# Saved first-layer weight splits: one two-part SBUF tensor with hi and lo views, its DRAM copy, and the store, reload and final wait around it

A Trainium2 kernel in raw Bass, reviewed for correctness before it was run.

## The reference

~~~python
import numpy as np
import jax
import jax.numpy as jnp
def _softmax(x, axis=-1):
    return jax.nn.softmax(x, axis=axis)
def _gelu(x):
    return jax.nn.gelu(x, approximate=True)
def _silu(x):
    return jax.nn.silu(x)
def _sigmoid(x):
    return jax.nn.sigmoid(x)
def _layernorm(x, axis=-1, eps=1e-05):
    m = jnp.mean(x, axis=axis, keepdims=True)
    v = jnp.var(x, axis=axis, keepdims=True)
    return (x - m) / jnp.sqrt(v + eps)
def _scatter_add(tgt, idx, src, axis=0):
    return tgt.at[idx].add(src)
def _segment_sum(src, seg, n):
    return jax.ops.segment_sum(src, seg, n)
kernel_name = 'mk_cond_seq_d2_seqx_r4_622d43'
def setup_inputs(seed: int=0):
    np.random.seed(seed)
    _w = jnp.asarray
    def _rec_inputs():
        import jax
        import jax.numpy as jnp
        _rk = jax.random.key(seed)
        x = 0.5 + 0.2887 * jax.random.normal(jax.random.fold_in(_rk, 1), (8, 256, 512), jnp.float32)
        _lenS = 256 - jax.random.randint(jax.random.fold_in(_rk, 7), (8,), 0, max(1, 256 // 4) + 1, jnp.int32)
        _lenS2 = 256 - jax.random.randint(jax.random.fold_in(_rk, 8), (8,), 0, max(1, 256 // 4) + 1, jnp.int32)
        itok_B_17_1546 = jax.random.randint(jax.random.fold_in(_rk, 12), (8,), 17, 1547, jnp.int32)
        itok_B_1_2 = jax.random.randint(jax.random.fold_in(_rk, 13), (8,), 1, 3, jnp.int32)
        return (x, itok_B_17_1546, itok_B_1_2, _lenS)
    x, itok_B_17_1546, itok_B_1_2, _lenS = _rec_inputs()
    def _L0_cond_setup():
        import jax, jax.numpy as jnp
        import numpy as np
        B, T, V = (8, 128, 512)
        H = 4 * V
        key = jax.random.key(seed)
        ks = jax.random.split(key, 16)
        s = lambda n: 1.0 / np.sqrt(n)
        inp = {'x': jax.random.uniform(ks[0], (B, T, V), dtype=jnp.float32), 'lens': jax.random.randint(ks[1], (B,), 1, T, dtype=jnp.int64), 'target_codes': jax.random.randint(ks[2], (B,), 0, V, dtype=jnp.int64), 'Wq': jax.random.normal(ks[3], (V, V), jnp.float32) * s(V), 'Wk': jax.random.normal(ks[4], (V, V), jnp.float32) * s(V), 'Wv': jax.random.normal(ks[5], (V, V), jnp.float32) * s(V), 'Wp': jax.random.normal(ks[6], (V, V), jnp.float32) * s(V), 'bp': jnp.zeros((V,), jnp.float32), 'cW1': jax.random.normal(ks[7], (V, H), jnp.float32) * s(V), 'cb1': jnp.zeros((H,), jnp.float32), 'cW2': jax.random.normal(ks[8], (H, V), jnp.float32) * s(H), 'cb2': jnp.zeros((V,), jnp.float32), 'mW1': jax.random.normal(ks[9], (2 * V, H), jnp.float32) * s(2 * V), 'mb1': jnp.zeros((H,), jnp.float32), 'mW2': jax.random.normal(ks[10], (H, V), jnp.float32) * s(H), 'mb2': jnp.zeros((V,), jnp.float32)}
        return inp
    _L0_cond_all = _L0_cond_setup()
    _L0_cond_in = {k: v for k, v in _L0_cond_all.items() if k in ('Wq', 'Wk', 'Wv', 'Wp', 'bp', 'cW1', 'cb1', 'cW2', 'cb2', 'mW1', 'mb1', 'mW2', 'mb2')}
    del _L0_cond_all
    def _L1_cond_setup():
        import jax, jax.numpy as jnp
        import numpy as np
        B, S, H = (8, 512, 512)
        BN = 256
        E = 3
        LN_EPS = 1e-05
        key = jax.random.key(seed)
        ks = jax.random.split(key, 8)
        stream = jax.random.randint(ks[0], (B,), 0, E, dtype=jnp.int32)
        hidden_states = jax.random.normal(ks[1], (B, S, H), dtype=jnp.float32)
        W_down = jax.random.normal(ks[2], (E, H, BN), dtype=jnp.float32) * 0.02
        b_down = jnp.zeros((E, BN), dtype=jnp.float32)
        W_up = jax.random.normal(ks[3], (E, BN, H), dtype=jnp.float32) * 0.02
        b_up = jnp.zeros((E, H), dtype=jnp.float32)
        ln_w = jnp.ones((E, H), dtype=jnp.float32)
        ln_b = jnp.zeros((E, H), dtype=jnp.float32)
        return {'stream': stream, 'hidden_states': hidden_states, 'W_down': W_down, 'b_down': b_down, 'W_up': W_up, 'b_up': b_up, 'ln_w': ln_w, 'ln_b': ln_b}
    _L1_cond_all = _L1_cond_setup()
    _L1_cond_in = {k: v for k, v in _L1_cond_all.items() if k in ('W_down', 'b_down', 'W_up', 'b_up', 'ln_w', 'ln_b')}
    del _L1_cond_all
    return {'x': x, 'itok_B_17_1546': itok_B_17_1546, 'itok_B_1_2': itok_B_1_2, '_lenS': _lenS, 'L0_cond_Wq': _L0_cond_in['Wq'], 'L0_cond_Wk': _L0_cond_in['Wk'], 'L0_cond_Wv': _L0_cond_in['Wv'], 'L0_cond_Wp': _L0_cond_in['Wp'], 'L0_cond_bp': _L0_cond_in['bp'], 'L0_cond_cW1': _L0_cond_in['cW1'], 'L0_cond_cb1': _L0_cond_in['cb1'], 'L0_cond_cW2': _L0_cond_in['cW2'], 'L0_cond_cb2': _L0_cond_in['cb2'], 'L0_cond_mW1': _L0_cond_in['mW1'], 'L0_cond_mb1': _L0_cond_in['mb1'], 'L0_cond_mW2': _L0_cond_in['mW2'], 'L0_cond_mb2': _L0_cond_in['mb2'], 'L1_cond_W_down': _L1_cond_in['W_down'], 'L1_cond_b_down': _L1_cond_in['b_down'], 'L1_cond_W_up': _L1_cond_in['W_up'], 'L1_cond_b_up': _L1_cond_in['b_up'], 'L1_cond_ln_w': _L1_cond_in['ln_w'], 'L1_cond_ln_b': _L1_cond_in['ln_b']}
def reference(x, itok_B_17_1546, itok_B_1_2, _lenS, L0_cond_Wq, L0_cond_Wk, L0_cond_Wv, L0_cond_Wp, L0_cond_bp, L0_cond_cW1, L0_cond_cb1, L0_cond_cW2, L0_cond_cb2, L0_cond_mW1, L0_cond_mb1, L0_cond_mW2, L0_cond_mb2, L1_cond_W_down, L1_cond_b_down, L1_cond_W_up, L1_cond_b_up, L1_cond_ln_w, L1_cond_ln_b):
    import jax
    import jax.numpy as jnp
    def _L0_cond_ref(x, lens, target_codes, Wq, Wk, Wv, Wp, bp, cW1, cb1, cW2, cb2, mW1, mb1, mW2, mb2):
        import jax, jax.numpy as jnp
        import numpy as np
        B, T, V = (8, 128, 512)
        H = 4 * V
        scale = V ** (-0.5)
        q = x @ Wq
        k = x @ Wk
        v = x @ Wv
        attn = jnp.einsum('btd,bTd->btT', q, k) * scale
        attn = jax.nn.softmax(attn, axis=-1)
        attn_out = jnp.einsum('btT,bTd->btd', attn, v) @ Wp + bp
        target_embed = jax.nn.one_hot(target_codes, V, dtype=x.dtype)[:, None, :]
        cms_out = jax.nn.gelu(attn_out @ cW1 + cb1, approximate=False) @ cW2 + cb2
        cms_out = cms_out + target_embed
        concat = jnp.concatenate([attn_out, cms_out], axis=-1)
        modifier = jax.nn.gelu(concat @ mW1 + mb1, approximate=False) @ mW2 + mb2
        out = jnp.clip(x + cms_out + modifier, 0.0, 1.0)
        return out
    def _L1_cond_ref(stream, hidden_states, W_down, b_down, W_up, b_up, ln_w, ln_b):
        import jax, jax.numpy as jnp
        import numpy as np
        B, S, H = (8, 512, 512)
        BN = 256
        E = 3
        LN_EPS = 1e-05
        Wd = W_down[stream]
        bd = b_down[stream]
        Wu = W_up[stream]
        bu = b_up[stream]
        g = ln_w[stream]
        b = ln_b[stream]
        residual = hidden_states
        h = jnp.einsum('bsh,bhk->bsk', hidden_states, Wd) + bd[:, None, :]
        h = jax.nn.gelu(h, approximate=False)
        h = jnp.einsum('bsk,bkh->bsh', h, Wu) + bu[:, None, :]
        h = residual + h
        mean = jnp.mean(h, axis=-1, keepdims=True)
        var = jnp.mean(jnp.square(h - mean), axis=-1, keepdims=True)
        h = (h - mean) * jax.lax.rsqrt(var + LN_EPS)
        return h * g[:, None, :] + b[:, None, :]
    x = _L0_cond_ref(x, _lenS, itok_B_17_1546, L0_cond_Wq, L0_cond_Wk, L0_cond_Wv, L0_cond_Wp, L0_cond_bp, L0_cond_cW1, L0_cond_cb1, L0_cond_cW2, L0_cond_cb2, L0_cond_mW1, L0_cond_mb1, L0_cond_mW2, L0_cond_mb2)
    x = _L1_cond_ref(itok_B_1_2, x, L1_cond_W_down, L1_cond_b_down, L1_cond_W_up, L1_cond_b_up, L1_cond_ln_w, L1_cond_ln_b)
    return x
_drawn_inputs = setup_inputs
def setup_inputs(seed=0):
    import zlib
    import numpy as np
    out = dict(_drawn_inputs(seed))
    spreads = {'L0_cond_bp': (0.0, 0.1),
     'L0_cond_cb1': (0.0, 0.1),
     'L0_cond_cb2': (0.0, 0.1),
     'L0_cond_mb1': (0.0, 0.1),
     'L0_cond_mb2': (0.0, 0.1),
     'L1_cond_b_down': (0.0, 0.1),
     'L1_cond_b_up': (0.0, 0.1),
     'L1_cond_ln_w': (1.0, 0.2),
     'L1_cond_ln_b': (0.0, 0.1)}
    factors = {'L0_cond_Wq': 8.0, 'L0_cond_Wk': 8.0}
    for name, (base, spread) in spreads.items():
        noise = np.random.default_rng([zlib.crc32(name.encode()), seed]).standard_normal(out[name].shape)
        drawn = base * np.exp(spread * noise) if base else spread * noise
        out[name] = jnp.asarray(drawn.astype(out[name].dtype))
    for name, factor in factors.items():
        out[name] = (out[name] * factor).astype(out[name].dtype)
    return out
~~~

## The kernel before

This version read memory that it had not written, or went out of bounds:

~~~text
RuntimeError: Attempt to read data for sbuf tensor w1_both0_65 (id: 49) accessed memory that's potentially conflicting with
  - w1_hi0_61 (line 62, 
~~~

Parts that the change does not touch are left out, as marked.

~~~python
from contextlib import ExitStack
import concourse.bass as bass
from concourse import mybir
F32 = mybir.dt.float32
F32R = mybir.dt.float32r
I32 = mybir.dt.int32
ACT = mybir.ActivationFunctionType
ALU = mybir.AluOpType
AX_X = mybir.AxisListType.X
P = 128
LN_EPS = 1e-5
KB = 1024
def build(nc, x, codes, experts, Wq, Wk, Wv, Wp, bp, cW1, cb1, cW2, cb2, mW1, mb1, mW2, mb2,
          W_down, b_down, W_up, b_up, ln_w, ln_b, out):
    B, T, V = x.shape
    H = cW1.shape[1]
    E, _, BN = W_down.shape
    SEQ = 2
    TB = SEQ * T
    NB = B // SEQ
    NBAT = NB // 2
    KT = V // P
    TT = TB // P
    TS = T // P
    MT = BN // P
    SCALE = float(V) ** -0.5
    NQ = H // (2 * P)
    QB = 3 * NQ
    RB = 2 * NQ
    EW = KT * BN
    x_rows = x.rearrange("b t v -> (b t) v")
    out_rows = out.rearrange("b t v -> (b t) v")
    cw1 = cW1.rearrange("(k p) n -> p k n", p=P)
    mw1 = mW1.rearrange("(k p) n -> p k n", p=P)
    cw2 = cW2.rearrange("(c p) n -> p c n", p=P)
    mw2 = mW2.rearrange("(c p) n -> p c n", p=P)
    square = [w.rearrange("(k p) n -> p k n", p=P) for w in (Wq, Wk, Wv, Wp)]
    down_v = W_down.rearrange("e (k p) n -> p (e k) n", p=P)
    up_v = W_up.rearrange("e (k p) n -> p (e k) n", p=P)
    bdown_v = b_down.rearrange("e (m p) -> (e m) p", p=P)
    row_of = lambda a: a.rearrange("(o b) -> o b", o=1)
    ln_v = (ln_w, ln_b)
    bup_v = b_up.rearrange("e (k p) -> (e k) p", p=P)
    proj_hi = nc.dram_tensor("proj_hi", (P, 2, KT * V), F32, kind="Internal").ap()
    proj_lo = nc.dram_tensor("proj_lo", (P, 2, KT * V), F32, kind="Internal").ap()
    pre_d = nc.dram_tensor("pre_d", (NQ - 3, P, 4 * TB), F32, kind="Internal").ap()
    KEPT = tuple(range(2, NQ)) + tuple(range(2 * NQ, QB))
    w1_d = nc.dram_tensor("w1_d", (len(KEPT), P, 2, 7 * 2 * P), F32, kind="Internal").ap()
    xt_d = nc.dram_tensor("xt_d", (2, P, KT * TB), F32, kind="Internal").ap()
    BIAS = ((bp, V), (cb1, H), (cb2, V), (mb1, H), (mb2, V))
    offs, at_row = [], 0
    for _, n in BIAS:
        offs.append(at_row)
        at_row += n // P
    NROW = at_row
    BP, CB1, CB2, MB1, MB2 = offs
    with ExitStack() as ctx:
        sb = lambda name, shape, dt=F32: ctx.enter_context(nc.sbuf_tensor(name, shape, dt))
        sem = lambda name: ctx.enter_context(nc.semaphore(name))
        arena = sb("arena", [P, 220 * 256])
        base = nc.sbuf_base - 220 * KB
        at = lambda name, off, shape, dt=F32: nc.alloc_sbuf_tensor_at(name, shape, dt, offset=base + off)
        X0, Y0, W1H, W1R, W2R, SB0, ACC0, R0, S0 = (k * KB for k in (0, 56, 112, 144, 152, 160, 184, 200, 216))
        ident = sb("ident", [P, P])
        bias = sb("bias", [P, NROW])
        bd_all = sb("bd_all", [P, B * MT])
        bu_all = sb("bu_all", [P, B * KT])
        BD, BU, NCOL = NROW, NROW + B * MT, NROW + B * (MT + KT)
        codes_i = sb("codes_i", [P, B], I32)
        codes_f = sb("codes_f", [P, B])
        feat_i = sb("feat_i", [P, KT], I32)
        feat_f = sb("feat_f", [P, KT])
        cb_all = sb("cb_all", [P, NB, KT, SEQ])
        exp_i = sb("exp_i", [1, B], I32)
        exp_n = sb("exp_n", [1, B])
        exp_f = sb("exp_f", [1, B])
        exp_id = sb("exp_id", [1, B], I32)
        mx = sb("mx", [P, TT])
        nmx = sb("nmx", [P, TT])
        rsum = sb("rsum", [P, TT])
        rinv = sb("rinv", [P, TT])
        stat = sb("stat", [P, TT, 6])
        mv = sb("mv", [P, TT, 2])
        veps = sb("veps", [P, TT])
        rstd = sb("rstd", [P, TT])
        mhalf = sb("mhalf", [P, TT])
        ssum = sb("ssum", [P, 2 * TT])
        nmean = sb("nmean", [P, 2 * TT])
        ssq = sb("ssq", [P, 2 * TT])
        warm = sb("warm", [P, 1])
        ta_hi = at("ta_hi", X0, [P, 7, 2, TB], F32R)
        ta_lo = at("ta_lo", X0 + 28 * KB, [P, 7, 2, TB], F32R)
        tc_hi = at("tc_hi", Y0, [P, 7, 2, TB], F32R)
        tc_lo = at("tc_lo", Y0 + 28 * KB, [P, 7, 2, TB], F32R)
        hid_hi = [at(f"hid_hi{i}", o, [P, 2, 2, 2, TB], F32R) for i, o in enumerate((Y0, X0))]
        hid_lo = [at(f"hid_lo{i}", o + 16 * KB, [P, 2, 2, 2, TB], F32R) for i, o in enumerate((Y0, X0))]
        w2_hi = [at(f"w2_hi{i}", o + 32 * KB, [P, 2, 2, V], F32R) for i, o in enumerate((Y0, X0))]
        w2_lo = [at(f"w2_lo{i}", o + 40 * KB, [P, 2, 2, V], F32R) for i, o in enumerate((Y0, X0))]
        w1_hi = [at(f"w1_hi{i}", W1H + o * KB, [P, 7, 2, P], F32R) for i, o in enumerate((18, 0))]
        w1_lo = [at(f"w1_lo{i}", W1H + (o + 7) * KB, [P, 7, 2, P], F32R) for i, o in enumerate((18, 0))]
        w1_both = [at(f"w1_both{i}", W1H + o * KB, [P, 2, 7 * 2 * P]) for i, o in enumerate((18, 0))]
        s_f = at("s_f", S0, [P, 4, 2, P])
        s_g = at("s_g", X0 + 52 * KB, [P, 4, 2, P])
        w1_raw = at("w1_raw", W1R, [P, 2, KT, 2 * P])
        w2_raw = at("w2_raw", W2R, [P, 2, 2, V])
        sbc = at("sbc", SB0, [P, 3, 4, TB])
        acc = at("acc", ACC0, [P, KT, 2 * TB])
        xf = at("xf", R0, [P, 2, KT, TB])
        xs = at("xs", W1H + 16 * KB, [P, 2, KT, TB])
        x_hi = at("x_hi", X0, [P, 2, KT, TB], F32R)
        x_lo = at("x_lo", X0 + 16 * KB, [P, 2, KT, TB], F32R)
        y_hi = [at(f"y_hi{i}", o, [P, KT, TB], F32R) for i, o in enumerate((X0 + 32 * KB, Y0 + 32 * KB))]
        y_lo = [at(f"y_lo{i}", o, [P, KT, TB], F32R) for i, o in enumerate((X0 + 40 * KB, Y0 + 40 * KB))]
        probs = at("probs", X0 + 48 * KB, [P, 2, TT, T])
        aw_hi = [at(f"aw_hi{i}", Y0 + o * KB, [P, KT * V], F32R) for i, o in enumerate((0, 16))]
        aw_lo = [at(f"aw_lo{i}", Y0 + o * KB, [P, KT * V], F32R) for i, o in enumerate((8, 24))]
        pT_hi = [at(f"pT_hi{i}", o, [P, SEQ, TS * T], F32R) for i, o in enumerate((Y0 + 48 * KB, SB0))]
        pT_lo = [at(f"pT_lo{i}", o, [P, SEQ, TS * T], F32R) for i, o in enumerate((Y0 + 52 * KB, SB0 + 4 * KB))]
        vv_hi = [at(f"vv_hi{i}", o, [P, TT, V], F32R) for i, o in enumerate((W1H, SB0 + 8 * KB))]
        vv_lo = [at(f"vv_lo{i}", o, [P, TT, V], F32R) for i, o in enumerate((W1H + 8 * KB, SB0 + 16 * KB))]
        ao = at("ao", ACC0, [P, 2, KT, TB])
        x_raw = at("x_raw", W2R, [P, TT, V])
        sjunk = at("sjunk", X0 + 24 * KB, [P, 5, 2, V])
        t_f = at("t_f", W2R, [P, 2, 2, TB])
        wq_raw = at("wq_raw", W1R, [P, KT, V])
        wk_raw = at("wk_raw", Y0 + 32 * KB, [P, KT, V])
        wv_raw = at("wv_raw", ACC0, [P, KT, V])
        wp_raw = at("wp_raw", ACC0 + 8 * KB, [P, KT, V])
        wt_hi = [at(f"wt_hi{i}", X0 + 16 * i * KB, [P, KT, V], F32R) for i in range(3)]
        wt_lo = [at(f"wt_lo{i}", X0 + (16 * i + 8) * KB, [P, KT, V], F32R) for i in range(3)]
        wp_hi = at("wp_hi", SB0, [P, KT, V], F32R)
        wp_lo = at("wp_lo", SB0 + 8 * KB, [P, KT, V], F32R)
        bias_rows = at("bias_rows", SB0 + 16 * KB, [P, P])
        e_raw = [at(f"e_raw{k}", o, [P, 2, EW]) for k, o in enumerate((W1R, W2R, X0 + 48 * KB))]
        pair = lambda name, off, shape, size: (at(name + "h", off, shape, F32R), at(name + "l", off + size * KB, shape, F32R))
        e_at = {o: pair(f"e{k}", o, [P, SEQ, EW], 8) for k, o in enumerate((SB0, R0, Y0, Y0 + 16 * KB))}
        e_dn = [e_at[o] for o in (SB0, SB0, R0, SB0)]
        e_up = [e_at[o] for o in (R0, R0, Y0, Y0 + 16 * KB)]
        xp = [pair(f"xp{k}", o, [P, KT, TB], 8) for k, o in enumerate((W1H, Y0, Y0 + 32 * KB, W1H))]
        h3 = [pair(f"h3{k}", o, [P, MT, TB], 4) for k, o in enumerate((X0 + 48 * KB, X0 + 32 * KB, W1H + 16 * KB,
                                                                      SB0 + 16 * KB))]
        gel = [at(f"gel{k}", o, [P, MT, TB]) for k, o in enumerate((S0, X0 + 40 * KB, W1H + 24 * KB, S0))]
        ln_p = [at(f"ln_p{k}", o, [P, SEQ, 2, V]) for k, o in enumerate((W2R, Y0, Y0 + 48 * KB, X0))]
        def z_tile(pp, t):
            return acc[:, t, pp * TB:(pp + 1) * TB]
        ps = [ctx.enter_context(nc.psum_tensor(f"bank{i}", [P, 512], F32)) for i in range(8)]
        wq_in, wk_in, wv_in = ([sem(f"w{w}_in{t}") for t in range(KT)] for w in "qkv")
        wp_in, bias_in, codes_in, experts_in, bd_in = (sem(n) for n in (
            "wp_in", "bias_in", "codes_in", "experts_in", "bd_in"))
        split_out, x_in, xd_out, xr_in = sem("split_out"), sem("x_in"), sem("xd_out"), sem("xr_in")
        aw_in = [sem(f"aw_in{s}") for s in range(3)]
        bu_in, xf_done, xb_done = sem("bu_in"), sem("xf_done"), sem("xb_done")
# ... lines 153 to 165 left out
        wtr_hi, wp_h, fold_hi, y_h, v_h, pT_h, exp_done, w1_h1, w1_h2, w2_h, e_h, xp_h, h3_h, t_hi = (
            sem(n) for n in ("wtr_hi", "wp_h", "fold_hi", "y_h", "v_h", "pT_h", "exp_done", "w1_h1",
                             "w1_h2", "w2_h", "e_h", "xp_h", "h3_h", "t_hi"))
        wtr_lo, wp_l, fold_lo, x_l, y_l, v_l, pT_l, w1_l1, w1_l2, w2_l, e_l, xp_l, h3_l, t_lo = (
            sem(n) for n in ("wtr_lo", "wp_l", "fold_lo", "x_l", "y_l", "v_l", "pT_l", "w1_l1", "w1_l2", "w2_l",
                             "e_l", "xp_l", "h3_l", "t_lo"))
        s1_done, s2_done, s5_done, c11_done, c12_done, c22_done, c21_done = (sem(n) for n in (
# ... lines 173 to 187 left out
        quad = lambda b, i: QB * b + i
        is_kept = lambda b, i: b > 0 and i in KEPT
        split_no = lambda b, i: quad(b, i) - (sum(1 for j in KEPT if j < i) if b else 0)
        kept_same = lambda b, i: sum(1 for j in KEPT if j < i and j % 2 == i % 2) if b else 0
        w1_landed = lambda b, i, part=1: 16 * (QB // 2 * b + i // 2 + kept_same(b, i) + part)
        w1_stored = lambda i: 64 + 16 * sum(1 for j in KEPT if j <= i)
        has_l2 = lambda i: 0 <= i < QB and phase_of(i) != 1
        l2_of = lambda b, i: RB * b + (i if i < NQ else i - NQ)
        T_ORDER = ("B11", "B21", "T1", "B22", "T2", "T3", "T4")
        T_NO = {n: k for k, n in enumerate(T_ORDER)}
        W_NO = {n: k for k, n in enumerate(("A11", "A12", "S1", "S2", "A22", "S3", "S4"))}
        BANKS = ((4, 5, 3), (0, 1, 2))
        TR_BANK, Y_BANK, S_BANK, V_BANK = (0, 0, 0, 4), (4, 4, 4, 0), (0, 0, 0, 4), (4, 4, 0, 4)
        E_STAGE = ((0, 0, 0, 0, 0, 0, 0, 0), (0, 0, 1, 1, 2, 2, 0, 0))
        E_LANDS = ((1, 1, 2, 2, 3, 3, 4, 4), (5, 5, 1, 1, 1, 1, 6, 6))
        E_RANK = ((0, 1, 2, 3, 4, 5, 6, 7), (0, 1, 4, 5, 2, 3, 6, 7))
        TILE = {"11": (0, 0, 0), "12": (0, 1, 1), "22": (1, 1, 2), "21": (1, 0, 3)}
        def mm3(dst, w_h, w_l, a_h, a_l, start, stop, **kw):
            nc.tensor.matmul(dst, w_l, a_h, start=start, stop=False, **kw)
            nc.tensor.matmul(dst, w_h, a_h, start=False, stop=False, **kw)
            return nc.tensor.matmul(dst, w_h, a_l, start=False, stop=stop, **kw)
        raws = ((wq_raw, wq_in), (wk_raw, wk_in), (wv_raw, wv_in))
        T_SEQ = ((0, 0), (1, 0), (0, 1), (1, 1), (0, 2), (1, 2), (0, 3), (1, 3), (2, 0), (2, 1), (2, 2), (2, 3))
        def load_weight_tile(queue, i, d):
            dst, landed = raws[i]
            cols = slice(d * P, (d + 1) * P)
            queue.dma_start(dst[:, :, cols], square[i][:, :, cols]).then_inc(landed[d], 16)
        def pe_prologue(pe):
# ... lines 216 to 255 left out
            pe.wait_ge(fold_lo, KT)
            pe.wait_ge(bias_in, 16 * len(BIAS))
            pe.wait_ge(bd_in, 16 * B)
            pe.wait_ge(bu_in, 16 * B)
# ... lines 260 to 279 left out
        def pe_y(pe, n):
# ... lines 281 to 286 left out
            for k in range(KT):
# ... lines 288 to 290 left out
                for j in (2, 3, 0, 1) if n == 3 else range(KT):
# ... lines 292 to 297 left out
                    elif k == 0 and n == 3 and j < 2:
                        pe.wait_ge(h3_l, j + 1)
                    w = slice(k * V + j * P, k * V + (j + 1) * P)
                    last = mm3(ps[Y_BANK[n] + j][:, :], aw_hi[0][:, w], aw_lo[0][:, w], x_hi[:, i, k, :],
                               x_lo[:, i, k, :], k == 0, k == KT - 1)
                    if k == KT - 1:
                        last.then_inc(y_mm[j], 1)
        def pe_scores(pe, n):
            i = n % 2
            pe.wait_ge(y_l, 4 * n + 4)
            for t in range(TT):
# ... lines 309 to 313 left out
                elif n == 2:
                    pe.wait_ge(y_l, 12 + (2, 3, 0, 1).index(t) + 1)
                elif t < 2:
                    pe.wait_ge(h3_l, 2 + t + 1)
                else:
                    pe.wait_ge(z_cent, t + 1)
                seq = slice(t // TS * T, (t // TS + 1) * T)
                for k in range(KT):
                    last = mm3(ps[S_BANK[n] + t][:, 0:T], y_hi[i][:, k, t * P:(t + 1) * P],
# ... lines 323 to 399 left out
        def pe_down(pe, n, parts=(0, 1)):
# ... lines 401 to 403 left out
            for m in parts:
# ... lines 405 to 412 left out
                for s in range(SEQ):
                    pe.wait_ge(e_l, 8 * bb + E_RANK[bb][4 * pp + s] + 1)
                    for k in range(KT):
                        if m == 0:
                            pe.wait_ge(xp_l, 4 * n + k + 1)
                        w = slice(k * BN + m * P, k * BN + (m + 1) * P)
                        last = mm3(ps[b0 + m][:, s * T:(s + 1) * T], d_hi[:, s, w], d_lo[:, s, w],
                                   p_hi[:, k, s * T:(s + 1) * T], p_lo[:, k, s * T:(s + 1) * T],
                                   k == 0, k == KT - 1)
                last.then_inc(down_mm, 1)
        def pe_up(pe, n):
# ... lines 424 to 444 left out
            for t in range(TT):
                s, tok = t // TS, slice(t * P, (t + 1) * P)
                pe.wait_ge(e_l, 8 * bb + E_RANK[bb][4 * pp + 2 + s] + 1)
                for m in range(MT):
                    w = slice(m * V, (m + 1) * V)
                    last = mm3(ps[b0 + t][:, :], t_hi3[:, m, tok], t_lo3[:, m, tok], u_hi[:, s, w],
                               u_lo[:, s, w], False, True, skip_group_check=True)
                last.then_inc(up_mm, 1)
        def pe_mlp(pe, b):
            def l1(i, bank, w, t, start):
# ... lines 455 to 458 left out
                for k in range(2):
                    last = mm3(ps[BANKS[i % 2][bank]][:, :], w1_hi[i % 2][:, W_NO[w], k, :],
                               w1_lo[i % 2][:, W_NO[w], k, :], hi[:, T_NO[t], k, :], lo[:, T_NO[t], k, :],
                               start and k == 0, k == 1, skip_group_check=True)
                return last
            def first(i, which):
                g, n = quad(b, i), split_no(b, i)
                if which == 1:
                    if is_kept(b, i):
# ... lines 468 to 492 left out
            def second(i, which):
                g = quad(b, i)
                if which == 7:
                    if is_kept(b, i):
                        pe.wait_ge(w1_in[i % 2], w1_landed(b, i, 2))
                    else:
                        pe.wait_ge(w1_l2, 2 * split_no(b, i) + 2)
                    pe.wait_ge(s2_done, g + 1)
                    l1(i, 0, "S3", "T3", False).then_inc(p7_mm, 1)
# ... lines 502 to 504 left out
                else:
                    if i < 2:
                        pe.wait_ge(w1_l2, 2 * split_no(b, i) + 2)
                    pe.wait_ge(s5_done, g + 1)
                    l1(i, 2, "S4", "B22", False).then_inc(p3_mm, 1)
            def l2(i, k):
# ... lines 511 to 524 left out
                for c in range(2):
                    w = slice(j * P, (j + 1) * P)
                    last = mm3(ps[6 + k % 2][:, :], w2_hi[reg][:, slot, c, w], w2_lo[reg][:, slot, c, w],
                               hid_hi[reg][:, slot, c, t, :], hid_lo[reg][:, slot, c, t, :], c == 0, c == 1)
# ... lines 529 to 555 left out
        def act_copy(dst, src):
            return nc.scalar.activation(dst, src, ACT.Copy)
        def raw_blocks(i):
            raw = w1_raw[:, i % 2, :, :]
            return raw[:, 0:2, 0:P], raw[:, 2:4, 0:P], raw[:, 0:2, P:2 * P], raw[:, 2:4, P:2 * P]
        def act_w1_first(act, b, i, part):
            if is_kept(b, i):
                return
            g, n = quad(b, i), split_no(b, i)
            sf = s_g if i == 1 else s_f
            a11, a12, _, _ = raw_blocks(i)
            if part == 0:
                act.wait_ge(w1_in[i % 2], w1_landed(b, i))
                if b == 0 and i - 2 in KEPT:
                    act.wait_ge(split_out, w1_stored(i - 2))
                if i >= 2:
                    act.wait_ge(p6_mm, g - 1)
# ... lines 573 to 575 left out
                elif b:
                    act.wait_ge(p3_mm, QB * b)
                    act.wait_ge(xd_out, 32 * b)
                act_copy(w1_hi[i % 2][:, 0, :, :], a11).then_inc(w1_h1, 1)
                act_copy(w1_hi[i % 2][:, 1, :, :], a12).then_inc(w1_h1, 1)
            else:
                act.wait_ge(s_step, 4 * n + 3)
                act_copy(w1_hi[i % 2][:, 2:4, :, :], sf[:, 0:2, :, :]).then_inc(w1_h1, 1)
        def act_w1_second(act, b, i):
            if is_kept(b, i):
                return
            g, n = quad(b, i), split_no(b, i)
            if i >= 2:
                act.wait_ge(p3_mm, g - 1)
            act_copy(w1_hi[i % 2][:, 4, :, :], raw_blocks(i)[3]).then_inc(w1_h2, 1)
            act.wait_ge(s_step, 4 * n + 4)
            act_copy(w1_hi[i % 2][:, 5:7, :, :], (s_g if i == 1 else s_f)[:, 2:4, :, :]).then_inc(w1_h2, 1)
        def act_w2(act, b, i):
            r = l2_of(b, i)
# ... lines 595 to 600 left out
        def act_slot_free(act, b, i, key):
            j = i - 3
            if j < 0:
                return
            if phase_of(j) == 1:
                act.wait_ge(pre_out[j % 3], 16 * pre_count(b, j))
# ... lines 607 to 645 left out
        def act_hid(act, b, i, key):
# ... lines 647 to 657 left out
            else:
                act.wait_ge(split_out, 64)
            act_copy(hid_hi[reg][:, r % 2, c, t, :], sbc[:, i % 3, tile, :]).then_inc(hid_h[key], 1)
        gelu_count = lambda b, i, key: l2_of(b, i) + 1 if key != "21" else NQ * b + (i - 2 * NQ) + 1
# ... lines 662 to 668 left out
        T_SLOT = {"T1": 0, "T2": 1, "T3": 0, "T4": 1}
        T_STEP = {"T1": 1, "T2": 2, "T3": 3, "T4": 4}
# ... lines 671 to 769 left out
        def act_down(act, n, parts=(0, 1)):
            bb, pp = divmod(n, 2)
            bank0 = (0, 4, 0, 2)[n]
            for m in parts:
                act.wait_ge(down_mm, 2 * n + m + 1)
                if m == 0:
                    if n == 0:
                        act.wait_ge(w1_l2, 2 * QB)
                    elif n == 1:
                        act.wait_ge(s_mm, 12)
# ... lines 780 to 950 left out
        A_STAT = ((0, 2), (0, 3), (1, 0), (1, 1), (1, 2))
        A_NO = {pt: c for c, pt in enumerate(A_STAT)}
# ... lines 953 to 978 left out
        def dve_s(dve, b, i):
# ... lines 980 to 984 left out
            if g and i != 1:
                dve.wait_ge(w1_l1, 3 * g)
                dve.wait_ge(w1_l2, 2 * g)
            dve.wait_ge(w1_in[i % 2], w1_landed(b, i))
            nc.vector.tensor_tensor(sf[:, 0, :, :], a21, a22, ALU.add).then_inc(s_step, 1)
# ... lines 990 to 994 left out
        def dve_w1_first(dve, b, i, parts=(0, 1, 2)):
            if is_kept(b, i):
                return
            g = split_no(b, i)
            a11, a12, _, _ = raw_blocks(i)
            for p in parts:
                dve.wait_ge(w1_h1, 3 * g + p + 1)
                if p < 2:
                    sub(w1_lo[i % 2][:, p, :, :], (a11, a12)[p], w1_hi[i % 2][:, p, :, :]).then_inc(w1_l1, 1)
                else:
                    sub(w1_lo[i % 2][:, 2:4, :, :], (s_g if i == 1 else s_f)[:, 0:2, :, :],
                        w1_hi[i % 2][:, 2:4, :, :]).then_inc(w1_l1, 1)
        def dve_w1_second(dve, b, i):
            if is_kept(b, i):
                return
            g = split_no(b, i)
            dve.wait_ge(w1_h2, 2 * g + 1)
            sub(w1_lo[i % 2][:, 4, :, :], raw_blocks(i)[3], w1_hi[i % 2][:, 4, :, :]).then_inc(w1_l2, 1)
            dve.wait_ge(w1_h2, 2 * g + 2)
            sub(w1_lo[i % 2][:, 5:7, :, :], (s_g if i == 1 else s_f)[:, 2:4, :, :], w1_hi[i % 2][:, 5:7, :, :]).then_inc(w1_l2, 1)
        def dve_w2(dve, b, i):
            r = l2_of(b, i)
# ... lines 1017 to 1054 left out
        def dve_evac(dve, b, i, k):
# ... lines 1056 to 1059 left out
            if r % RB == 0:
                return
            dve.wait_ge(l2_mm, 8 * r + k + 1)
            dve.wait_ge(evac, 8 * r + (0 if r % RB == 1 else k - 7))
# ... lines 1064 to 1144 left out
        def dve_expert_piece(dve, bb, k):
            pp, part, s = k // 4, k // 2 % 2, k % 2
            hi, lo = (e_up if part else e_dn)[2 * bb + pp]
            dve.wait_ge(e_h, 8 * bb + E_RANK[bb][k] + 1)
            sub(lo[:, s, :], e_raw[E_STAGE[bb][k]][:, s, :], hi[:, s, :]).then_inc(e_l, 1)
# ... lines 1150 to 1186 left out
        R_TILE = ((0, 2), (0, 3), (1, 0), (1, 1), (1, 3), (1, 2))
        R_NO = {pt: 4 * NBAT - 3 + c + 1 for c, pt in enumerate(R_TILE)}
        def dve_eps_last(dve, pp, t):
            one = slice(t, t + 1)
            if (pp, t) in A_NO:
                col = slice(TT * pp + t, TT * pp + t + 1)
                dve.wait_ge(ssq_done, A_NO[(pp, t)] + 1)
                nc.vector.tensor_scalar(veps[:, one], ssq[:, col], 1.0 / V, LN_EPS, ALU.mult, ALU.add).then_inc(ve_done, 1)
# ... lines 1195 to 1233 left out
        def dve_prologue(dve):
# ... lines 1235 to 1246 left out
            for h in range(2):
                dve.wait_ge(wp_h, h + 1)
                sub(wp_lo[:, 2 * h:2 * h + 2, :], wp_raw[:, 2 * h:2 * h + 2, :], wp_hi[:, 2 * h:2 * h + 2, :]).then_inc(wp_l, 1)
            cols = lambda k: slice(k * V, (k + 1) * V)
            for slot, bank0, tiles in ((0, 0, range(KT)), (1, 4, (0, 1))):
                dve_tiles(dve, fold_hi, slot * KT, bank0, lambda k: aw_hi[slot][:, cols(k)],
# ... lines 1253 to 1334 left out
        def dve_mlp_flat(dve, b, it):
            third = it >= 2 * NQ
            if it == 2 * NQ + 1:
# ... lines 1338 to 1351 left out
                dve_hid(dve, b, it - 1, "22")
                return
            if it == NQ + 2:
                dve_evac(dve, b, NQ - 1, 7)
# ... lines 1356 to 1401 left out
        def dve_mlp(dve, b):
            for it in range(QB + 2):
                if it == QB + 1 and b + 1 == NBAT:
                    dve_mlp_end(dve, b)
                    return
                if NQ + 2 <= it < 2 * NQ + 2:
                    dve_mlp_flat(dve, b, it)
# ... lines 1409 to 1489 left out
            dve_evac(dve, b, QB - 1, 7)
            dve_clip(dve, 2 * b + 1)
        def dve_expert_last(dve):
            bb = NBAT - 1
            dve_xp(dve, 2 * bb + 1)
            for k in (5, 2, 3):
                dve_expert_piece(dve, bb, k)
            dve_h3(dve, 2 * bb)
            for k in (6, 7):
                dve_expert_piece(dve, bb, k)
            dve_h3(dve, 2 * bb + 1)
            dve_norm(dve, 2 * bb, (0,))
            dve_norm_last(dve)
        def dve_program(dve):
            dve_prologue(dve)
            for b in range(NBAT):
                dve_attention(dve, b)
                dve_mlp(dve, b)
            dve_expert_last(dve)
        def pool_program(pool):
            nc.gpsimd.memset(ident[:, :], 0.0).then_inc(iotas, 1)
            nc.gpsimd.iota(feat_i[:, :], pattern=[[P, KT]], base=0, channel_multiplier=1).then_inc(iotas, 1)
            pool.wait_ge(iotas, 2)
            nc.gpsimd.affine_select(out=ident[:, :], in_=ident[:, :], compare_op=ALU.not_equal, fill=1.0, base=0,
                                    pattern=[[-1, P]], channel_multiplier=1).then_inc(ident_ready, 1)
            pool.wait_ge(consts, 1)
            halves = [slice(2 * h, 2 * h + 2) for h in range(2)]
            singles = [slice(t, t + 1) for t in range(TT)]
            for n in range(NB):
                last = (halves[0], singles[2], singles[3]) if n == NB - 2 else tuple(singles[t] for t in (0, 1, 3, 2))
                for c, part in enumerate(halves if n < NB - 2 else last):
                    pool.wait_ge(ve_done, (2 * n if n < NB - 1 else 2 * NB - 1) + c + 1)
                    nc.gpsimd.tensor_tensor(rstd[:, part], veps[:, part], mhalf[:, part], ALU.pow).then_inc(rstd_done, 1)
        def expert_id(sp, seq):
            return sp.value_load(exp_id[0:1, seq:seq + 1], min_val=0, max_val=E - 1)
        def kept_part(t, part):
            blocks = slice(0, 4 * 2 * P) if part == 1 else slice(4 * 2 * P, 7 * 2 * P)
            return t[:, :, blocks]
        def load_kept(sp, b, i, part):
            sp.wait_ge(w1_in[i % 2], w1_landed(b, i, part) - 16)
            if i >= 2:
                sp.wait_ge(p6_mm if part == 1 else p3_mm, quad(b, i - 2) + 1)
            sp.dma_start(kept_part(w1_both[i % 2], part), kept_part(w1_d[KEPT.index(i), :, :, :], part))\
                .then_inc(w1_in[i % 2], 16)
        def store_kept(sp, i):
            sp.dma_start(w1_d[KEPT.index(i), :, :, :], w1_both[i % 2][:, :, :]).then_inc(split_out, 16)
        def load_w1(sp, b, i):
            src = (cw1[:, 0:KT, :], mw1[:, 0:KT, :], mw1[:, KT:2 * KT, :])[phase_of(i)]
            c = chunk_of(i) * 2 * P
            sp.dma_start(w1_raw[:, i % 2, :, :], src[:, :, c:c + 2 * P]).then_inc(w1_in[i % 2], 16)
        def load_w2(sp, b, i):
            r = l2_of(b, i)
            src = mw2 if phase_of(i) else cw2
            c = 2 * chunk_of(i)
            sp.dma_start(w2_raw[:, r % 2, :, :], src[:, c:c + 2, :]).then_inc(w2_in[r % 2], 16)
        def load_x(sp, n):
            sp.dma_start(x_raw[:, :, :], x_rows[n * TB:(n + 1) * TB, :].rearrange("(t p) v -> p t v", p=P))\
                .then_inc(x_in, 16)
        def load_piece(sp, bb, k):
            pp, part, s = k // 4, k // 2 % 2, k % 2
            stage = E_STAGE[bb][k]
            e = expert_id(sp, 4 * bb + 2 * pp + s)
            if part:
                sp.dma_start(e_raw[stage][:, s, :].rearrange("p (k n) -> p k n", k=MT),
                             up_v[:, bass.ds(e * MT, MT), :]).then_inc(e_in[stage][s], 16)
            else:
                sp.dma_start(e_raw[stage][:, s, :].rearrange("p (k n) -> p k n", k=KT),
                             down_v[:, bass.ds(e * KT, KT), :]).then_inc(e_in[stage][s], 16)
        def load_norm(sp, n):
            bb, pp = divmod(n, 2)
            for s in range(SEQ):
                e = expert_id(sp, 4 * bb + 2 * pp + s)
                for i, src in enumerate(ln_v):
                    sp.dma_start(ln_p[n][:, s, i, :], src[bass.ds(e, 1), :].to_broadcast([P, V])).then_inc(ln_in[pp], 16)
        def store_pair(sp, n):
            bb, pp = divmod(n, 2)
            for t in range(TT):
                sp.wait_ge(z_done[pp], 4 * bb + t + 1)
                sp.dma_start(out_rows[n * TB + t * P:n * TB + (t + 1) * P, :], z_tile(pp, t)).then_inc(stored[pp], 16)
        def sync_mlp(sp, b):
            for it in range(QB + 2):
                if it + 2 < QB and not is_kept(b, it + 2):
                    last = max(j for j in range(it + 1) if j % 2 == it % 2 and not is_kept(b, j))
                    sp.wait_ge(w1_l2, 2 * split_no(b, last) + 2)
                    if is_kept(b, it):
                        sp.wait_ge(w1_in[it % 2], w1_landed(b, it, 2))
                    load_w1(sp, b, it + 2)
                if b == 0 and it in KEPT:
                    sp.wait_ge(w1_l2, 2 * it + 2)
                    store_kept(sp, it)
                if it + 2 < QB and is_kept(b, it + 2):
                    load_kept(sp, b, it + 2, 1)
                if 1 <= it < QB - 1 and is_kept(b, it + 1):
                    load_kept(sp, b, it + 1, 2)
                if has_l2(it):
                    r = l2_of(b, it)
                    if it in (0, 1, 2 * NQ, 2 * NQ + 1):
                        sp.wait_ge(t_lo, 14 * b + 7 * (it // NQ // 2) + 6 + it % 2)
                    if r >= 2:
                        sp.wait_ge(w2_l, r - 1)
                    load_w2(sp, b, it)
                if it == QB - 2 and b + 1 == NBAT:
                    load_piece(sp, b, 4)
                    load_piece(sp, b, 5)
                if it == QB and b + 1 == NBAT:
                    sp.wait_ge(w1_l2, 2 * QB * NBAT)
                    load_piece(sp, b, 0)
                    load_piece(sp, b, 1)
                if b and it == 4:
                    sp.wait_ge(up_mm, 8 * b)
                    sp.wait_ge(xd_out, 32 * b)
                    for t in range(2):
                        sp.dma_start(xf[:, t, :, :].rearrange("p k n -> p (k n)"), xt_d[t, :, :]).then_inc(xr_in, 16)
                j = it - 1
                if NQ <= j < 2 * NQ - 3:
                    g = quad(b, j)
                    sp.wait_ge(c12_done, g + 1)
                    sp.wait_ge(c21_done, g + 1)
                    sp.dma_start(pre_d[j - NQ, :, :], sbc[:, j % 3, :, :].rearrange("p c n -> p (c n)"))\
                        .then_inc(pre_out[j % 3], 16)
                j = it + 1
                if 2 * NQ + 3 <= j < QB:
                    for key in ("11", "12", "22", "21"):
                        sp.wait_ge(hid_l[key], l2_of(b, j - 3) + 1)
                    src = NQ + chunk_of(j)
                    sp.wait_ge(pre_out[src % 3], 16 * pre_count(b, src))
                    sp.dma_start(sbc[:, j % 3, :, :].rearrange("p c n -> p (c n)"), pre_d[chunk_of(j), :, :])\
                        .then_inc(pre_in[j % 3], 16)
        def sync_program(sp):
            for i, d in T_SEQ:
                load_weight_tile(sp, i, d)
            sp.dma_start(wp_raw[:, :, :], square[3]).then_inc(wp_in, 16)
            sp.wait_ge(ids_ready, 1)
            for b in range(B):
                e = expert_id(sp, b)
                sp.dma_start(bias_rows[BD + b * MT:BD + (b + 1) * MT, :], bdown_v[bass.ds(e * MT, MT), :]).then_inc(bd_in, 16)
                sp.dma_start(bias_rows[BU + b * KT:BU + (b + 1) * KT, :], bup_v[bass.ds(e * KT, KT), :]).then_inc(bu_in, 16)
            load_x(sp, 0)
            sp.dma_start(codes_i[:, :], row_of(codes).to_broadcast([P, B])).then_inc(codes_in, 16)
            sp.wait_ge(wtr_mm, 2 * KT)
            load_w1(sp, 0, 0)
            load_w1(sp, 0, 1)
# ... lines 1632 to 1635 left out
            for slot in range(2):
                sp.dma_start(proj_hi[:, slot, :], aw_hi[slot][:, :].bitcast(F32)).then_inc(split_out, 16)
                sp.dma_start(proj_lo[:, slot, :], aw_lo[slot][:, :].bitcast(F32)).then_inc(split_out, 16)
            sync_mlp(sp, 0)
            for b in range(1, NBAT):
                sp.wait_ge(w2_l, RB * b)
                load_x(sp, 2 * b)
                sp.wait_ge(w1_l2, 2 * QB * b)
                load_piece(sp, b - 1, 0)
                load_piece(sp, b - 1, 1)
                sp.wait_ge(p3_mm, QB * b)
                sp.wait_ge(split_out, 64)
                half = KT * V // 2
                for h in range(2):
                    cols = slice(h * half, (h + 1) * half)
                    sp.dma_start(aw_hi[0][:, cols].bitcast(F32), proj_hi[:, 0, cols]).then_inc(aw_in[2 * h], 16)
                    sp.dma_start(aw_lo[0][:, cols].bitcast(F32), proj_lo[:, 0, cols]).then_inc(aw_in[2 * h], 16)
# ... lines 1653 to 1710 left out
_INS = ['x', 'itok_B_17_1546', 'itok_B_1_2', 'L0_cond_Wq', 'L0_cond_Wk', 'L0_cond_Wv', 'L0_cond_Wp', 'L0_cond_bp',
# ... lines 1712 to 1714 left out
def kernel(**inputs):
# ... lines 1716 to 1720 left out
    for name in _INS:
        a = np.ascontiguousarray(inputs[name])
        arrays[f"in_{name}"] = a
        args.append(nc.dram_tensor(f"in_{name}", a.shape, mybir.dt.from_np(a.dtype), kind="ExternalInput").ap())
    shape = inputs['x'].shape
    args.append(nc.dram_tensor("out_0", shape, F32, kind="ExternalOutput").ap())
    build(nc, *args)
    r = run(nc, [arrays], core_ids=[0])
    return r.results[0]["out_0"]
~~~

## The change

The first batch splits each first-layer weight block into hi and lo float32r parts. Fourteen of the 24 quads are saved to DRAM so that the second batch reloads them instead of splitting again. The change makes `w1_both` the only SBUF tensor of each buffer, with `w1_hi` and `w1_lo` as views of it, so that the store and the matmuls go through the tensor that was written. It also lowers the last `w1_l2` wait to the number of splits that really run.

~~~diff
--- before.py
+++ after.py
@@ -44,9 +44,9 @@
     proj_hi = nc.dram_tensor("proj_hi", (P, 2, KT * V), F32, kind="Internal").ap()
     proj_lo = nc.dram_tensor("proj_lo", (P, 2, KT * V), F32, kind="Internal").ap()
     pre_d = nc.dram_tensor("pre_d", (NQ - 3, P, 4 * TB), F32, kind="Internal").ap()
     KEPT = tuple(range(2, NQ)) + tuple(range(2 * NQ, QB))
-    w1_d = nc.dram_tensor("w1_d", (len(KEPT), P, 2, 7 * 2 * P), F32, kind="Internal").ap()
+    w1_d = nc.dram_tensor("w1_d", (len(KEPT), P, 2, 7, 2, P), F32, kind="Internal").ap()
     xt_d = nc.dram_tensor("xt_d", (2, P, KT * TB), F32, kind="Internal").ap()
     BIAS = ((bp, V), (cb1, H), (cb2, V), (mb1, H), (mb2, V))
     offs, at_row = [], 0
     for _, n in BIAS:
@@ -95,11 +95,11 @@
         hid_hi = [at(f"hid_hi{i}", o, [P, 2, 2, 2, TB], F32R) for i, o in enumerate((Y0, X0))]
         hid_lo = [at(f"hid_lo{i}", o + 16 * KB, [P, 2, 2, 2, TB], F32R) for i, o in enumerate((Y0, X0))]
         w2_hi = [at(f"w2_hi{i}", o + 32 * KB, [P, 2, 2, V], F32R) for i, o in enumerate((Y0, X0))]
         w2_lo = [at(f"w2_lo{i}", o + 40 * KB, [P, 2, 2, V], F32R) for i, o in enumerate((Y0, X0))]
-        w1_hi = [at(f"w1_hi{i}", W1H + o * KB, [P, 7, 2, P], F32R) for i, o in enumerate((18, 0))]
-        w1_lo = [at(f"w1_lo{i}", W1H + (o + 7) * KB, [P, 7, 2, P], F32R) for i, o in enumerate((18, 0))]
-        w1_both = [at(f"w1_both{i}", W1H + o * KB, [P, 2, 7 * 2 * P]) for i, o in enumerate((18, 0))]
+        w1_both = [at(f"w1_both{i}", W1H + o * KB, [P, 2, 7, 2, P], F32R) for i, o in enumerate((18, 0))]
+        w1_hi = [t[:, 0, :, :, :] for t in w1_both]
+        w1_lo = [t[:, 1, :, :, :] for t in w1_both]
         s_f = at("s_f", S0, [P, 4, 2, P])
         s_g = at("s_g", X0 + 52 * KB, [P, 4, 2, P])
         w1_raw = at("w1_raw", W1R, [P, 2, KT, 2 * P])
         w2_raw = at("w2_raw", W2R, [P, 2, 2, V])
@@ -1522,18 +1522,19 @@
                     nc.gpsimd.tensor_tensor(rstd[:, part], veps[:, part], mhalf[:, part], ALU.pow).then_inc(rstd_done, 1)
         def expert_id(sp, seq):
             return sp.value_load(exp_id[0:1, seq:seq + 1], min_val=0, max_val=E - 1)
         def kept_part(t, part):
-            blocks = slice(0, 4 * 2 * P) if part == 1 else slice(4 * 2 * P, 7 * 2 * P)
-            return t[:, :, blocks]
+            return (t[:, :, 0:4, :, :] if part == 1 else t[:, :, 4:7, :, :]).rearrange("p h w k n -> p h (w k n)")
         def load_kept(sp, b, i, part):
             sp.wait_ge(w1_in[i % 2], w1_landed(b, i, part) - 16)
             if i >= 2:
                 sp.wait_ge(p6_mm if part == 1 else p3_mm, quad(b, i - 2) + 1)
-            sp.dma_start(kept_part(w1_both[i % 2], part), kept_part(w1_d[KEPT.index(i), :, :, :], part))\
+            sp.dma_start(kept_part(w1_both[i % 2][:, :, :, :, :], part).bitcast(F32),
+                         kept_part(w1_d[KEPT.index(i), :, :, :, :, :], part))\
                 .then_inc(w1_in[i % 2], 16)
         def store_kept(sp, i):
-            sp.dma_start(w1_d[KEPT.index(i), :, :, :], w1_both[i % 2][:, :, :]).then_inc(split_out, 16)
+            sp.dma_start(w1_d[KEPT.index(i), :, :, :, :, :].rearrange("p h w k n -> p (h w k n)"),
+                         w1_both[i % 2][:, :, :, :, :].rearrange("p h w k n -> p (h w k n)").bitcast(F32)).then_inc(split_out, 16)
         def load_w1(sp, b, i):
             src = (cw1[:, 0:KT, :], mw1[:, 0:KT, :], mw1[:, KT:2 * KT, :])[phase_of(i)]
             c = chunk_of(i) * 2 * P
             sp.dma_start(w1_raw[:, i % 2, :, :], src[:, :, c:c + 2 * P]).then_inc(w1_in[i % 2], 16)
@@ -1591,9 +1592,9 @@
                 if it == QB - 2 and b + 1 == NBAT:
                     load_piece(sp, b, 4)
                     load_piece(sp, b, 5)
                 if it == QB and b + 1 == NBAT:
-                    sp.wait_ge(w1_l2, 2 * QB * NBAT)
+                    sp.wait_ge(w1_l2, 2 * split_no(NBAT - 1, QB))
                     load_piece(sp, b, 0)
                     load_piece(sp, b, 1)
                 if b and it == 4:
                     sp.wait_ge(up_mm, 8 * b)
~~~

## The check

The check is the build for the chip, then a run in the instruction-level simulator with its race detector on. The run must end, and the outputs must be finite and agree with the reference within bounds. The ways it can end:

A. it passes
B. a data race: two accesses to the same memory (SBUF, PSUM or DRAM) that nothing orders, a PSUM bank conflict among them
C. a semaphore race: a wait that different increments can meet, or an increment or clear that is not ordered with a wait and can change what the wait sees
D. deadlock or hang: instructions wait on each other for ever, whether the build finds the cycle, the simulator stops, or the run times out
E. NaN or inf turns up in an output or on the way
F. wrong values: finite, but they differ from the reference by more than the check allows
G. a read of memory that was never written or still holds another tile's data, or an access out of bounds
H. the build refuses the kernel: no space, an operand or instruction that the hardware rules do not allow, or a check of the builder such as low-precision accumulation
I. the chip stops the program with an error

## The review, before the run

Numbers used: NQ = 8, QB = 24, NBAT = 2. `KEPT` is 2..7 and 16..23, which is 14 quads.

**Aliasing and layout: safe.**
- `w1_hi` and `w1_lo` are now slices of `w1_both`, so the store reads the tensor that ACT and DVE wrote.
- Blocks 0, 1, 2:4, 4 and 5:7 are written for both halves, so the store reads no unwritten byte.
- Each buffer is 14 KB, at W1H+18 and W1H+0, as before.
- `(w k n)` has strides 256, 128 and 1, so both rearranges merge. Source and destination shapes agree.
- `.bitcast(F32)` avoids a casting DMA, as the `aw_hi` stores already do.

**Counts: safe where visible.**
- `split_no(1, 24)` is 48 − 14 = 34, so the new wait is 68. DVE posts 48 + 2·10 = 68. The old 96 could never be reached.
- `w1_landed(1, 16, 1) - 16` is 16·23. On even parity there are 12 loads from batch 0, one for quad 0, six for quads 2, 4 and 6, and four for quads 8 to 14, which is 23.
- `load_kept` waits for the previous load on its semaphore, and `load_w1` after a kept quad does the same. `w1_in` therefore never has two DMAs in flight on one parity.
- SP blocks on p6 of quad `it` only after part 1 of `it` and `it+1` and part 2 of `it` have been issued. No cycle appears.

**`split_out`: least trusted.**
- Four projection stores and fourteen kept stores all increment this one semaphore. ACT waits on partial totals: `act.wait_ge(split_out, w1_stored(i - 2))`.
- `store_kept` has no guard like the one in `load_kept`. SP waits only for `w1_l2 >= 2 * it + 2`.
- Take i = 4, where ACT needs store 2 and waits for 80. Store 3 is issued once `w1_l2` reaches 8, which needs only the second half of quad 3's split.
- `act_w1_second(3)` waits for p3 of quad 1, while `act_w1_first(4, 0)` waits for p6 of quad 2. The natural ACT order puts the former first, though the ACT schedule is not shown.
- Store 3 can then be in flight while ACT waits for 80, and 64 + 16 is reached by either store. Nothing orders the completion of store 2 before the issue of store 3.
- The Trainium skill, "DMA: Bandwidth & Descriptors", says completion is not FIFO per issuing engine. It also says that two DMAs in flight on one semaphore can fill each other's count.
- If store 3 meets the wait, ACT overwrites `w1_both0` while store 2 still reads it. The pattern recurs at later kept quads.
- Waiting for `w1_stored(it) - 16` before each store, or a semaphore per parity, would close it.

**Part 2 of quad 2 in batch 1: second doubt.**
- `load_kept(1, 2, 2)` overwrites A22, S3 and S4 after p3 of quad 0.
- The branch `if i < 2: pe.wait_ge(w1_l2, ...)` before the S4 product suggests that p3 runs before p7 and p4 for quads 0 and 1.
- SP has also waited for p6 of quad 1. That covers p4 of quad 0 only if quad 0 finishes before p6 of quad 1.
- If the two quads are interleaved in `T_ORDER`, the DMA races with the reads of S3 and A22. ACT may be covered by its other waits, but SP is not.

**Stores 22 and 23.** No visible wait on `split_out` covers their SBUF reads before W1H is used again, nor their DRAM writes before the batch 1 reload. `sp.wait_ge(split_out, 64)` does not. A wait in the omitted code may.

**Other buffers.** Part 1 reloads follow p6, which frees blocks 0 to 3. Later part 2 reloads follow p3. At the end of the last batch `e_raw[0]` reuses `w1_raw` only after all 34 splits. PSUM use is unchanged.

**Numerics.** The saved hi and lo bits are reloaded unchanged, so the matmul operands match a fresh split.

The saved-weight path in batch 1 is new: the old wait for 96 shows that it could not have finished before. The unguarded `split_out` counts come first in execution.

Chances: A 20%, B 26%, C 37%, D 5%, E 1%, F 4%, G 4%, H 3%, I 0%.

Forecast: C

## The result

The version failed with a semaphore race.

~~~text
SemaphoreRace: SP (I-375) increments semaphore 117:split_out from 80 to 96 and is not ordered after Activation (I-1488)'s wait for it >= 80, which can be met by SP (I-369) (incremented it to 80) and also by this update: on hardware the wait may pass after either.
~~~

## The repair

A later version passed the same check. Against the failing version:

~~~diff
--- before.py
+++ after.py
@@ -1522,22 +1522,25 @@
                     nc.gpsimd.tensor_tensor(rstd[:, part], veps[:, part], mhalf[:, part], ALU.pow).then_inc(rstd_done, 1)
         def expert_id(sp, seq):
             return sp.value_load(exp_id[0:1, seq:seq + 1], min_val=0, max_val=E - 1)
         def kept_part(t, part):
             return (t[:, :, 0:4, :, :] if part == 1 else t[:, :, 4:7, :, :]).rearrange("p h w k n -> p h (w k n)")
         def load_kept(sp, b, i, part):
             sp.wait_ge(w1_in[i % 2], w1_landed(b, i, part) - 16)
             if i >= 2:
                 sp.wait_ge(p6_mm if part == 1 else p3_mm, quad(b, i - 2) + 1)
+                if part == 2 and i < 4:
+                    sp.wait_ge(p4_mm, quad(b, i - 2) + 1)
             sp.dma_start(kept_part(w1_both[i % 2][:, :, :, :, :], part).bitcast(F32),
                          kept_part(w1_d[KEPT.index(i), :, :, :, :, :], part))\
                 .then_inc(w1_in[i % 2], 16)
         def store_kept(sp, i):
+            sp.wait_ge(split_out, w1_stored(i) - 16)
             sp.dma_start(w1_d[KEPT.index(i), :, :, :, :, :].rearrange("p h w k n -> p (h w k n)"),
                          w1_both[i % 2][:, :, :, :, :].rearrange("p h w k n -> p (h w k n)").bitcast(F32)).then_inc(split_out, 16)
         def load_w1(sp, b, i):
             src = (cw1[:, 0:KT, :], mw1[:, 0:KT, :], mw1[:, KT:2 * KT, :])[phase_of(i)]
             c = chunk_of(i) * 2 * P
             sp.dma_start(w1_raw[:, i % 2, :, :], src[:, :, c:c + 2 * P]).then_inc(w1_in[i % 2], 16)
         def load_w2(sp, b, i):
             r = l2_of(b, i)
             src = mw2 if phase_of(i) else cw2
~~~

## Which parts matter

Each of these was run through the same check:

- only the part of the repair at lines 1531 to 1531 (from `sp.dma_start(kept_part(w1_both[i % 2][:, :, :, :, :], part).bitcast(F3`) of the failing version: failed with a semaphore race, as before
- only the part of the repair at lines 1535 to 1535 (from `sp.dma_start(w1_d[KEPT.index(i), :, :, :, :, :].rearrange("p h w k n -`) of the failing version: failed with a data race ("RaceCondition: Single-core race (core 0) / WRITE(w1_both0_61) without proper synchronization with prior op READ(w1_both0_61) which is PE instruction #3030, but this WRITE is only synchronized with PE instructions through #3023. The current op is SDMA packets on HWDGE queue of SP (qSPDynamicHW) engines 0,1,2,3,4,5,6,7,8,9,10,11,12,13,14,15 (#139 on engine 0). / Prior Instruction I-9957 :  PE Matmult wait:S[t_lo]>=20 out=[dt.float32@bank4_set:[[512, 128], [1, 512]]] in=[dt.float32r@ta_hi_49_set+5120:[[7168, 128], [1, 512]], dt.float32r@w1_both0_61_set+3072")

## Why

**Counting the semaphore.** `split_out` gets 64 from the four projection stores (two slots, hi and lo). Each `store_kept(sp, i)` adds 16. `KEPT` begins 2, 3, 4, so the store of quad 2 takes the count from 64 to 80 and the store of quad 3 from 80 to 96. These are the two updates in the message.

The waiter is `act.wait_ge(split_out, w1_stored(i - 2))` in `act_w1_first`. Its first use is i = 4 in batch 0, where `w1_stored(2)` is 64 + 16 = 80. It is meant to say that the store of quad 2 has finished reading `w1_both0`, because the next ACT copies write `w1_hi[0]`, a view of that tensor.

**Why 80 is ambiguous.** In `sync_mlp`, the wait that guards a store is `sp.wait_ge(w1_l2, 2 * it + 2)`. For quad 3 that is 8, reached when DVE has split quads 0 to 3. By the tool's message that is not ordered after ACT's wait in quad 4, and no printed line makes SP wait for store 2 to complete before store 3.

Both stores can therefore be in flight while ACT waits. Each raises the same semaphore in parts, so a mix of their increments can reach 80. The checker reports the missing order: the update from 80 to 96 "is not ordered after" the wait for 80.

**Where it came from.** The previous version has the same store without a guard and the same count. It stopped on a refused read of `w1_both0`. Making `w1_hi` and `w1_lo` views of `w1_both` removed that stop, and the check then reached this fault. The views, the rearranges, the bitcasts and the lowered final wait did not create it.

**The repair.** The line `sp.wait_ge(split_out, w1_stored(i) - 16)` at the top of `store_kept` holds each store until all earlier ones have landed. For quad 3 it waits for 80, so the wait for 80 can be met only once store 2 is complete. This is a cure: it adds the missing order. The price is that SP stands still until the previous store ends.

Run with that line alone, the semaphore race is gone and a data race appears. So the other repaired line plays no part in the first failure but removes a second fault.

**The second fault.** The message names a PE read of `w1_both0` at offset 3072 with `ta_hi` at 5120. Counted in elements, one half of `w1_both` holds 7·256 = 1792. 3072 − 1792 = 1280 = 5·256, which is block 5, S3, of the lo half. 5120 = 5·1024, which is T3, and bank 4 is `BANKS[0][0]`.

This is the product `l1(i, 0, "S3", "T3", False)` on an even quad. The wait `t_lo` >= 20 is 14 + 6, which points to batch 1 and fits quad 0. The write that meets it fits `load_kept(sp, 1, 2, 2)`, whose only wait of its own on a PE count was for `p3_mm` of quad 0. The review inferred, from the extra wait before S4, that p3 comes early in quads 0 and 1.

The added `p4_mm` wait for `i < 4` covers it. Alone it leaves the semaphore race as before. The pass needs both lines.

**Not settled.** The PE order of p3, p7 and p4 in quads 0 and 1 lies in omitted lines. That p4 follows the S3 read is inferred from the pass. Whether the waits for 64 were also ambiguous before the guard is not shown, since each failing run shows one error only.

## On a chip

It could do harm on a chip. The Trainium skill, "DMA: Bandwidth & Descriptors", says that two DMAs in flight on one semaphore can fill each other's count before the earlier has landed; by the code, ACT could then overwrite `w1_both0` while store 2 still reads it, and batch 1 would reload damaged weights. No run on a chip is shown, so how often this would happen is unknown.

## The review in hindsight

The review was right, and on the wait and the store that the tool named. The deciding step was to set ACT's wait of 80 beside the condition for issuing store 3: "Store 3 is issued once `w1_l2` reaches 8, which needs only the second half of quad 3's split." From there it found that "64 + 16 is reached by either store", which is the tool's statement almost word for word. Its proposed guard, `w1_stored(it) - 16`, is the repair's line for this fault.

It also ordered the faults correctly. Its second doubt, part 2 of quad 2 in batch 1, is borne out by the run with the guard alone: the read decodes to S3, one of the two blocks it named.

Its third doubt, stores 22 and 23, was left open to the omitted code. The repaired version passes, so the check raises nothing there. The alternative of "a semaphore per parity" was not run.

## What to carry to other kernels

When several DMAs add to one semaphore and another engine waits for a partial total, check that no DMA beyond that total can be issued until the full total has arrived. Issue order on one queue is not completion order.

Compare sibling helpers: here `load_kept` waited for the preceding count and `store_kept` did not. A repair that removes an early stop can expose code that the check had not reached, so count the waits of that later path too, including whether the product a wait names is really the last reader in every trip.
